# Start-up rework: first three groups gathered straight from the clamped id array, constant fills moved from GpSimd to the Vector engine, semaphore counts adjusted

A Trainium2 kernel in raw Bass, reviewed for correctness before it was run.

## The reference

~~~python
import numpy as np
import jax
import jax.numpy as jnp
def _softmax(x, axis=-1):
    return jax.nn.softmax(x, axis=axis)
def _gelu(x):
    return jax.nn.gelu(x, approximate=True)
def _silu(x):
    return jax.nn.silu(x)
def _sigmoid(x):
    return jax.nn.sigmoid(x)
def _layernorm(x, axis=-1, eps=1e-05):
    m = jnp.mean(x, axis=axis, keepdims=True)
    v = jnp.var(x, axis=axis, keepdims=True)
    return (x - m) / jnp.sqrt(v + eps)
def _scatter_add(tgt, idx, src, axis=0):
    return tgt.at[idx].add(src)
def _segment_sum(src, seg, n):
    return jax.ops.segment_sum(src, seg, n)
kernel_name = 'mk_lm_tower_d1_tok_ids256_r4_a9478b'
def setup_inputs(seed: int=0):
    np.random.seed(seed)
    _w = jnp.asarray
    def _rec_inputs():
        import jax
        import jax.numpy as jnp
        _rk = jax.random.key(seed)
        x = jax.random.randint(jax.random.fold_in(_rk, 1), (128, 128), 0, 100001, jnp.int32)
        return x
    x = _rec_inputs()
    def _L0_tok_setup():
        import jax, jax.numpy as jnp
        import numpy as np
        NUM_ITEMS = 25000
        D = 64
        FOURIER_DIM = 64
        VISIT_DIM = 24
        RESIDUAL_SCALE = 0.1
        LN_EPS = 1e-05
        def _layer_norm(x, gamma, beta):
            mu = jnp.mean(x, axis=-1, keepdims=True)
            var = jnp.mean(jnp.square(x - mu), axis=-1, keepdims=True)
            return (x - mu) * jax.lax.rsqrt(var + LN_EPS) * gamma + beta
        key = jax.random.key(seed)
        ks = jax.random.split(key, 12)
        item_ids = jax.random.randint(ks[0], (128, 512), 0, NUM_ITEMS + 1)
        emb_table = 0.02 * jax.random.normal(ks[1], (NUM_ITEMS + 1, D), dtype=jnp.float32)
        emb_table = emb_table.at[0].set(0.0)
        geo_table = jax.random.normal(ks[2], (NUM_ITEMS + 1, FOURIER_DIM), dtype=jnp.float32)
        visit_table = jax.random.uniform(ks[3], (NUM_ITEMS + 1, VISIT_DIM), dtype=jnp.float32)
        def xavier(k, fan_in, fan_out):
            lim = np.sqrt(6.0 / (fan_in + fan_out))
            return jax.random.uniform(k, (fan_in, fan_out), jnp.float32, -lim, lim)
        w_item = xavier(ks[4], D, D)
        b_item = jnp.zeros((D,), jnp.float32)
        w_geo = xavier(ks[5], FOURIER_DIM, D)
        b_geo = jnp.zeros((D,), jnp.float32)
        w_visit = xavier(ks[6], VISIT_DIM, D)
        b_visit = jnp.zeros((D,), jnp.float32)
        w_fuse = xavier(ks[7], 3 * D, D)
        b_fuse = jnp.zeros((D,), jnp.float32)
        ln_gamma = jnp.ones((D,), jnp.float32)
        ln_beta = jnp.zeros((D,), jnp.float32)
        return dict(item_ids=item_ids, emb_table=emb_table, geo_table=geo_table, visit_table=visit_table, w_item=w_item, b_item=b_item, w_geo=w_geo, b_geo=b_geo, w_visit=w_visit, b_visit=b_visit, w_fuse=w_fuse, b_fuse=b_fuse, ln_gamma=ln_gamma, ln_beta=ln_beta)
    _L0_tok_all = _L0_tok_setup()
    _L0_tok_in = {k: v for k, v in _L0_tok_all.items() if k in ('emb_table', 'geo_table', 'visit_table', 'w_item', 'b_item', 'w_geo', 'b_geo', 'w_visit', 'b_visit', 'w_fuse', 'b_fuse', 'ln_gamma', 'ln_beta')}
    del _L0_tok_all
    def _L0_attn_setup():
        import jax, jax.numpy as jnp
        import numpy as np
        DIM = 64
        HEADS = 4
        HEAD_DIM = DIM // HEADS
        SCALE = HEAD_DIM ** (-0.5)
        key = jax.random.key(seed)
        ks = jax.random.split(key, 9)
        B, N, C = (2, 1024, DIM)
        x = jax.random.normal(ks[0], (B, N, C), dtype=jnp.float32)
        lim = np.sqrt(6.0 / (C + C)).astype(np.float32)
        def w(k):
            return jax.random.uniform(k, (C, C), dtype=jnp.float32, minval=-lim, maxval=lim)
        return {'x': x, 'Wq': w(ks[1]), 'bq': jnp.zeros((C,), jnp.float32), 'Wk': w(ks[2]), 'bk': jnp.zeros((C,), jnp.float32), 'Wv': w(ks[3]), 'bv': jnp.zeros((C,), jnp.float32), 'Wo': w(ks[4]), 'bo': jnp.zeros((C,), jnp.float32)}
    _L0_attn_all = _L0_attn_setup()
    _L0_attn_in = {k: v for k, v in _L0_attn_all.items() if k in ('Wq', 'bq', 'Wk', 'bk', 'Wv', 'bv', 'Wo', 'bo')}
    del _L0_attn_all
    def _L0_ffn_setup():
        import jax, jax.numpy as jnp
        import numpy as np
        B, S, D = (8, 1024, 64)
        H = 4 * D
        CAPACITY = 0.5
        key = jax.random.key(seed)
        ks = jax.random.split(key, 6)
        x = jax.random.normal(ks[0], (B, S, D), dtype=jnp.float32)
        attention_mask = jnp.zeros((B, 1, 1, S), dtype=jnp.float32)
        wr = jax.random.normal(ks[1], (D, 1), dtype=jnp.float32) * 0.02
        br = jnp.zeros((1,), dtype=jnp.float32)
        w1 = jax.random.normal(ks[2], (D, H), dtype=jnp.float32) * 0.02
        b1 = jnp.zeros((H,), dtype=jnp.float32)
        w2 = jax.random.normal(ks[3], (H, D), dtype=jnp.float32) * 0.02
        b2 = jnp.zeros((D,), dtype=jnp.float32)
        return {'x': x, 'attention_mask': attention_mask, 'wr': wr, 'br': br, 'w1': w1, 'b1': b1, 'w2': w2, 'b2': b2}
    _L0_ffn_all = _L0_ffn_setup()
    _L0_ffn_in = {k: v for k, v in _L0_ffn_all.items() if k in ('attention_mask', 'wr', 'br', 'w1', 'b1', 'w2', 'b2')}
    del _L0_ffn_all
    return {'x': x, 'L0_tok_emb_table': _L0_tok_in['emb_table'], 'L0_tok_geo_table': _L0_tok_in['geo_table'], 'L0_tok_visit_table': _L0_tok_in['visit_table'], 'L0_tok_w_item': _L0_tok_in['w_item'], 'L0_tok_b_item': _L0_tok_in['b_item'], 'L0_tok_w_geo': _L0_tok_in['w_geo'], 'L0_tok_b_geo': _L0_tok_in['b_geo'], 'L0_tok_w_visit': _L0_tok_in['w_visit'], 'L0_tok_b_visit': _L0_tok_in['b_visit'], 'L0_tok_w_fuse': _L0_tok_in['w_fuse'], 'L0_tok_b_fuse': _L0_tok_in['b_fuse'], 'L0_tok_ln_gamma': _L0_tok_in['ln_gamma'], 'L0_tok_ln_beta': _L0_tok_in['ln_beta'], 'L0_attn_Wq': _L0_attn_in['Wq'], 'L0_attn_bq': _L0_attn_in['bq'], 'L0_attn_Wk': _L0_attn_in['Wk'], 'L0_attn_bk': _L0_attn_in['bk'], 'L0_attn_Wv': _L0_attn_in['Wv'], 'L0_attn_bv': _L0_attn_in['bv'], 'L0_attn_Wo': _L0_attn_in['Wo'], 'L0_attn_bo': _L0_attn_in['bo'], 'L0_ffn_attention_mask': _L0_ffn_in['attention_mask'], 'L0_ffn_wr': _L0_ffn_in['wr'], 'L0_ffn_br': _L0_ffn_in['br'], 'L0_ffn_w1': _L0_ffn_in['w1'], 'L0_ffn_b1': _L0_ffn_in['b1'], 'L0_ffn_w2': _L0_ffn_in['w2'], 'L0_ffn_b2': _L0_ffn_in['b2']}
def reference(x, L0_tok_emb_table, L0_tok_geo_table, L0_tok_visit_table, L0_tok_w_item, L0_tok_b_item, L0_tok_w_geo, L0_tok_b_geo, L0_tok_w_visit, L0_tok_b_visit, L0_tok_w_fuse, L0_tok_b_fuse, L0_tok_ln_gamma, L0_tok_ln_beta, L0_attn_Wq, L0_attn_bq, L0_attn_Wk, L0_attn_bk, L0_attn_Wv, L0_attn_bv, L0_attn_Wo, L0_attn_bo, L0_ffn_attention_mask, L0_ffn_wr, L0_ffn_br, L0_ffn_w1, L0_ffn_b1, L0_ffn_w2, L0_ffn_b2):
    import jax
    import jax.numpy as jnp
    def _L0_tok_ref(item_ids, emb_table, geo_table, visit_table, w_item, b_item, w_geo, b_geo, w_visit, b_visit, w_fuse, b_fuse, ln_gamma, ln_beta):
        import jax, jax.numpy as jnp
        import numpy as np
        NUM_ITEMS = 25000
        D = 64
        FOURIER_DIM = 64
        VISIT_DIM = 24
        RESIDUAL_SCALE = 0.1
        LN_EPS = 1e-05
        def _layer_norm(x, gamma, beta):
            mu = jnp.mean(x, axis=-1, keepdims=True)
            var = jnp.mean(jnp.square(x - mu), axis=-1, keepdims=True)
            return (x - mu) * jax.lax.rsqrt(var + LN_EPS) * gamma + beta
        gelu = lambda x: jax.nn.gelu(x, approximate=False)
        safe_ids = jnp.clip(item_ids, 0, emb_table.shape[0] - 1)
        item_emb = emb_table[safe_ids]
        fourier_feat = geo_table[safe_ids]
        visit_feat = visit_table[safe_ids]
        item_h = gelu(item_emb @ w_item + b_item)
        geo_h = gelu(fourier_feat @ w_geo + b_geo)
        visit_h = gelu(visit_feat @ w_visit + b_visit)
        cat = jnp.concatenate([item_h, geo_h, visit_h], axis=-1)
        fused = _layer_norm(gelu(cat @ w_fuse + b_fuse), ln_gamma, ln_beta)
        valid_mask = (item_ids != 0)[..., None].astype(fused.dtype)
        fused = fused * valid_mask
        return item_emb + RESIDUAL_SCALE * fused
    def _L0_attn_ref(x, Wq, bq, Wk, bk, Wv, bv, Wo, bo):
        import jax, jax.numpy as jnp
        import numpy as np
        DIM = 64
        HEADS = 4
        HEAD_DIM = DIM // HEADS
        SCALE = HEAD_DIM ** (-0.5)
        B, N, C = x.shape
        x = jnp.clip(x, -10000.0, 10000.0)
        def heads(t):
            return t.reshape(B, N, HEADS, HEAD_DIM).transpose(0, 2, 1, 3)
        q = heads((x @ Wq.T + bq).astype(jnp.float32))
        k = heads((x @ Wk.T + bk).astype(jnp.float32))
        v = heads((x @ Wv.T + bv).astype(jnp.float32))
        attn = jnp.einsum('bhnd,bhmd->bhnm', q, k) * SCALE
        attn = jax.nn.softmax(attn, axis=-1)
        out = jnp.einsum('bhnm,bhmd->bhnd', attn, v)
        out = out.transpose(0, 2, 1, 3).reshape(B, N, C)
        out = out.astype(jnp.bfloat16).astype(jnp.float32)
        return out @ Wo.T + bo
    def _L0_ffn_ref(x, attention_mask, wr, br, w1, b1, w2, b2):
        import jax, jax.numpy as jnp
        import numpy as np
        B, S, D = (8, 1024, 64)
        H = 4 * D
        CAPACITY = 0.5
        b, s, d = x.shape
        weights = (jnp.einsum('bsd,do->bso', x, wr) + br)[..., 0]
        k = max(1, int(CAPACITY * s))
        kk = k - 1 if k > 1 else 1
        _, idx = jax.lax.top_k(weights, k)
        sel_idx = idx[:, :kk]
        sel = jnp.take_along_axis(x, sel_idx[:, :, None], axis=1)
        h = jax.nn.gelu(jnp.einsum('bkd,dh->bkh', sel, w1) + b1)
        y = jnp.einsum('bkh,hd->bkd', h, w2) + b2
        w_sel = jnp.take_along_axis(weights, sel_idx, axis=1)
        y = y * w_sel[..., None]
        batch_idx = jnp.arange(b)[:, None]
        processed = jnp.zeros_like(x).at[batch_idx, sel_idx].set(y)
        return processed + x
    h = _L0_tok_ref(x, L0_tok_emb_table, L0_tok_geo_table, L0_tok_visit_table, L0_tok_w_item, L0_tok_b_item, L0_tok_w_geo, L0_tok_b_geo, L0_tok_w_visit, L0_tok_b_visit, L0_tok_w_fuse, L0_tok_b_fuse, L0_tok_ln_gamma, L0_tok_ln_beta)
    h = h + _L0_attn_ref(_layernorm(h, axis=-1), L0_attn_Wq, L0_attn_bq, L0_attn_Wk, L0_attn_bk, L0_attn_Wv, L0_attn_bv, L0_attn_Wo, L0_attn_bo)
    h = h + _L0_ffn_ref(_layernorm(h, axis=-1), L0_ffn_attention_mask, L0_ffn_wr, L0_ffn_br, L0_ffn_w1, L0_ffn_b1, L0_ffn_w2, L0_ffn_b2)
    return h
_drawn_inputs = setup_inputs
def setup_inputs(seed=0):
    import zlib
    import numpy as np
    out = dict(_drawn_inputs(seed))
    spreads = {'L0_tok_b_item': (0.0, 0.1),
     'L0_tok_b_geo': (0.0, 0.1),
     'L0_tok_b_visit': (0.0, 0.1),
     'L0_tok_b_fuse': (0.0, 0.1),
     'L0_tok_ln_gamma': (1.0, 0.2),
     'L0_tok_ln_beta': (0.0, 0.1),
     'L0_attn_bq': (0.0, 0.652),
     'L0_attn_bk': (0.0, 0.8),
     'L0_attn_bv': (0.0, 0.1),
     'L0_attn_bo': (0.0, 0.1),
     'L0_ffn_b1': (0.0, 0.8),
     'L0_ffn_b2': (0.0, 0.8)}
    factors = {'L0_tok_w_item': 2.709, 'L0_ffn_wr': 8.0, 'L0_ffn_w1': 8.0, 'L0_ffn_w2': 8.0}
    for name, (base, spread) in spreads.items():
        noise = np.random.default_rng([zlib.crc32(name.encode()), seed]).standard_normal(out[name].shape)
        drawn = base * np.exp(spread * noise) if base else spread * noise
        out[name] = jnp.asarray(drawn.astype(out[name].dtype))
    for name, factor in factors.items():
        out[name] = (out[name] * factor).astype(out[name].dtype)
    return out
~~~

## The kernel before

This version passed the check below.

Parts that the change does not touch are left out, as marked.

~~~python
from contextlib import ExitStack
import concourse.bass as bass
from concourse import mybir
F32 = mybir.dt.float32
F32R = mybir.dt.float32r
BF16 = mybir.dt.bfloat16
I32 = mybir.dt.int32
ALU = mybir.AluOpType
ACT = mybir.ActivationFunctionType
AX = mybir.AxisListType.X
P = 128
D = 64
VD = 24
FEAT = 2 * D + VD
HEADS = 4
HD = D // HEADS
VC = 32
HID = 4 * D
GB = 4
NG = P // GB
GT = GB * P
ROW = P // HEADS
KEEP = P // 2 - 1
LN_EPS = 1e-5
SCALE = HD ** -0.5
LOWEST = -3.0e38
FIRST = 4
TAIL = P - GB * 4
PARTS = ((0, TAIL), (TAIL, P))
DVE_SUMS = ((0, 16), (16, 8), (24, 8), (32, 8), (40, 8), (48, 8), (TAIL, 8), (P - GB, GB))
POOL_SUMS = ((56, 8), (64, 8), (72, 8), (80, 8), (88, 8), (96, 8), (104, 8), (TAIL + 8, 4))
ACT_SCALES = (1, 2, 3)
STORES = "PPPDDPPPPDDDDPDD"
_COLS = [
# ... lines 35 to 44 left out
PACKED = _at
def build(nc, ids, table, turned, packed, out):
    with ExitStack() as ctx:
        def sb(name, shape, dt=F32):
            return ctx.enter_context(nc.sbuf_tensor(name, shape, dt))
        def sem(name):
            return ctx.enter_context(nc.semaphore(name))
# ... lines 52 to 60 left out
        ids_sb = sb("ids_sb", [P, P], I32)
        idx_all = sb("idx_all", [P, P], I32)
        valid = sb("valid", [P, P])
        R = sb("R", [P, P, D])
        Y = sb("Y", [P, P, D])
        W = sb("W", [P, P])
        idx = [sb(f"idx{p}", [P, GB], I32) for p in range(2)]
        G = [sb(f"G{p}", [P, GB + 1, FEAT]) for p in range(2)]
        gv = sb("gv", [P, GB, VD])
# ... lines 70 to 78 left out
        rm1 = sb("rm1", [P, GB])
        minus_half = sb("minus_half", [P, GB])
        c1 = sb("c1", [P, GB, D])
        t1 = sb("t1", [P, GB, D])
# ... lines 83 to 90 left out
        V = [sb(f"V{p}", [P, GB, HEADS, VC]) for p in range(2)]
        neg_max = sb("neg_max", [P, P])
        max_t = sb("max_t", [GB * HEADS, P])
        prob = sb("prob", [P, GB, HEADS, P])
# ... lines 95 to 113 left out
        psum = ctx.enter_context(nc.psum_tensor("psum", [P, 8, 512], F32))
# ... lines 115 to 117 left out
        consts_ready = sem("consts_ready")
        zeros_ready = sem("zeros_ready")
        ids_ready = sem("ids_ready")
        gathered = [sem(f"gathered{p}") for p in range(2)]
        S = {n: sem(n) for n in (
            "idx_ready", "gv_ready", "gt_ready", "vt_ready", "gt_out", "vt_out", "ig_ready",
            "vi_ready",
            "cat_ready", "catv_ready", "fu_ready", "fused_ready", "ft_ready",
            "st1_ready", "mv1_ready", "ve1_ready", "rs1_ready", "rm1_ready", "c1_ready", "t1_ready", "s1_ready", "c2_ready", "c3_ready",
            "u0_ready", "u_ready", "h1_ready", "st2_ready", "mv2_ready",
            "ve2_ready", "rs2_ready", "x2_ready",
            "xt_ready", "x2t_ready", "q_ready", "k_ready", "v_ready",
# ... lines 130 to 142 left out
        passed = sem("passed")
        def wait(eng, name, per, g, k=None, alone=False):
            k = per if k is None else k
            if type(g) is int:
# ... lines 147 to 150 left out
            eng.wait_ge(S[name], g * per + k)
            if alone and type(g) is not int:
                eng.sem_inc(passed, 1)
        def ends(eng, name, per, g, k=None, alone=False):
            if type(g) is int:
                wait(eng, name, per, g, k, alone)
        def on(g):
            return type(g) is not int or 0 <= g < NG
        def of(tile, g):
            return tile[:, bass.ds(g * GB, GB)]
        def pipeline(eng, step, ahead=2):
            turns = (NG - ahead - FIRST) // 2
            for i in range(-2, FIRST):
                step(i, i % 2, i // 2)
            with eng.Fori(0, turns) as t:
                for odd in range(2):
                    step(t * 2 + (FIRST + odd), odd, t + FIRST // 2)
            for i in range(FIRST + 2 * turns, NG - 2):
                step(i, i % 2, i // 2)
        def late(i):
            return type(i) is int and i >= NG
        def filling(i):
            return type(i) is int and i < 0
        def ffn_bank(d):
            return 1 if late(d + 1) else 6
        Q_BANKS, K_BANKS = (3, 4), (1, 2)
        def two_banks(banks, part=0):
            first, last = banks
            return psum[:, first:last + 1, part * 2 * P:(part + 1) * 2 * P]
        def by_row(tile):
            return tile.rearrange("p (r n) -> p r n", r=2)
        def slot(s):
            at = s % 2 * 2 + s // 2
            return slice(at * P, (at + 1) * P), at
        def wo_bank(e):
            return bank[3] if late(e + 1) else bank[6]
        def items(tile):
            apart = 2 * FEAT + D
            pairs = tile.rearrange("p b f -> p (b f)")[:, 0:2 * apart].rearrange(
                "p (j r) -> p j r", j=2)
            return pairs[:, :, 0:2 * FEAT].rearrange("p j (b f) -> p j b f", b=2)[:, :, :, 0:D]
        def in_pairs(tile):
            return tile[:, :, :].rearrange("p (j b) d -> p j b d", j=2)
        block = ctx.enter_context(nc.Block())
        @block.sync
        def _(sp):
            sp.dma_start(ids_sb[:, :], ids).then_inc(ids_in, 16)
            sp.dma_start(wt[:, :], packed).then_inc(consts_in, 16)
            sp.wait_ge(zeros_ready, 3)
            def step(i, odd, half):
                c = i
                if on(c):
                    wait(sp, "max_t_ready", 1, c)
                    sp.dma_start(q_s[odd][HD:P:ROW, :].rearrange("h (b q) -> h b q", b=GB),
                                 max_t[:, :]).then_inc(S["max_row_in"], 16)
            pipeline(sp, step)
            step(NG - 2, 0, NG // 2 - 1)
            step(NG - 1, 1, NG // 2 - 1)
            def store(first, count):
                sp.dma_start(out[first:first + count, :, :].rearrange("b t d -> t b d"),
                             R[:, first:first + count, :]).then_inc(stored, 16)
            n_dve = n_pool = 0
            for who in STORES:
                if who == "D":
                    sp.wait_ge(summed, n_dve + 1)
                    store(*DVE_SUMS[n_dve])
                    n_dve += 1
                else:
                    sp.wait_ge(pool_summed, n_pool + 1)
                    store(*POOL_SUMS[n_pool])
                    n_pool += 1
            sp.wait_ge(stored, 16 * len(STORES))
        @block.gpsimd
        def _(pool):
            def fetch(g, par):
                wait(pool, "idx_ready", 1, g, alone=True)
                wait(pool, "gt_ready", 1, g - 2, alone=True)
                wait(pool, "gv_ready", 1, g - 2, alone=True)
                wait(pool, "u_ready", 1, g - 2, alone=True)
                for b in range(GB):
                    pool.indirect_dma_start(
                        G[par][:, b, :], None, turned if b >= 2 else table,
                        bass.IndirectOffsetOnAxis(ap=idx[par][:, b:b + 1], axis=0),
                    ).then_inc(gathered[par], 16)
            def rstd(ve, rs, src, dst, g):
                wait(pool, src, 1, g, alone=True)
                pool.tensor_tensor(rs[:, :], ve[:, :], minus_half[:, :], ALU.pow
                                   ).then_inc(S[dst], 1)
            def base(g, par):
                wait(pool, "h1_ready", 1, g - 1, alone=True)
                pool.tensor_tensor(
                    u0[:, :, :], of(valid, g).unsqueeze(2).to_broadcast([P, GB, D]),
                    b_tenth[:, :].unsqueeze(1).to_broadcast([P, GB, D]), ALU.mult
                ).then_inc(S["u0_ready"], 1)
                wait(pool, "u0_ready", 1, g, alone=True)
                pool.tensor_tensor(in_pairs(u), in_pairs(u0), items(G[par][:, :, :]), ALU.add
                                   ).then_inc(S["u_ready"], 1)
            def visit(g, par, g_half):
                pool.wait_ge(gathered[par], g_half * 64 + 64)
                wait(pool, "vt_ready", 1, g - 1, alone=True)
                pool.tensor_copy(gv[:, :, :], G[par][:, 0:GB, 2 * D:FEAT]).then_inc(S["gv_ready"], 1)
            pool.wait_ge(ids_ready, 2)
            fetch(0, 0)
            pool.memset(minus_half[:, :], -0.5)
            pool.memset(neg_max[:, :], 0.0)
            pool.memset(o[:, :, :], 0.0).then_inc(zeros_ready, 1)
            pool.wait_ge(zeros_ready, 1)
            pool.memset(o[:, :, D:D + 1], 1.0).then_inc(zeros_ready, 1)
            for p in range(2):
                pool.memset(V[p][:, :, :, HD + 1:VC], 0.0)
                last = pool.memset(V[p][:, :, :, HD:HD + 1], 1.0)
            last.then_inc(zeros_ready, 1)
            visit(0, 0, 0)
            pool.wait_ge(consts_ready, 1)
            base(0, 0)
            def add_routed(n):
                first, count = POOL_SUMS[n]
                part = slice(first, first + count)
                pool.tensor_tensor(Y[:, part, :], Y[:, part, :],
                                   coef[:, part].unsqueeze(2).to_broadcast([P, count, D]),
                                   ALU.mult).then_inc(pool_scaled, 1)
                pool.wait_ge(pool_scaled, n + 1)
                pool.tensor_tensor(R[:, part, :], R[:, part, :], Y[:, part, :], ALU.add
                                   ).then_inc(pool_summed, 1)
            def weighted(d):
                wait(pool, "x3_ready", 1, d, alone=True)
                wait(pool, "w_ready", 1, d - 1, alone=True)
                pool.tensor_tensor(xw[:, :, :], x3[:, :, :],
                                   w["wr"].unsqueeze(1).to_broadcast([P, GB, D]), ALU.mult
                                   ).then_inc(S["xw_ready"], 1)
            def add_x3(d):
                wait(pool, "x3_ready", 1, d, alone=True)
                pool.tensor_tensor(of(R, d), of(R, d), x3[:, :, :], ALU.add
                                   ).then_inc(S["r_ready"], 1)
            def step(i, odd, half):
                a, d, nxt = i + 2, i - 2, i + 3
                if on(d):
                    rstd(ve3, rs3, "ve3_ready", "rs3_ready", d)
                if on(nxt):
                    fetch(nxt, 1 - odd)
                if on(a):
                    rstd(ve1, rs1, "ve1_ready", "rs1_ready", a)
                if on(nxt):
                    visit(nxt, 1 - odd, half + 1 + odd)
                if on(d):
                    weighted(d)
                if on(d):
                    add_x3(d)
                if on(nxt):
                    base(nxt, 1 - odd)
                if on(a):
                    rstd(ve2, rs2, "ve2_ready", "rs2_ready", a)
            pipeline(pool, step, ahead=3)
            rstd(ve3, rs3, "ve3_ready", "rs3_ready", NG - 4)
            weighted(NG - 4)
            add_x3(NG - 4)
            rstd(ve3, rs3, "ve3_ready", "rs3_ready", NG - 3)
            weighted(NG - 3)
            add_x3(NG - 3)
            pool.wait_ge(coef_ready, 1)
            wait(pool, "y_ready", 1, TAIL // GB - 1)
            add_routed(0)
            rstd(ve3, rs3, "ve3_ready", "rs3_ready", NG - 2)
            weighted(NG - 2)
            add_x3(NG - 2)
            add_routed(1)
            add_routed(2)
            rstd(ve3, rs3, "ve3_ready", "rs3_ready", NG - 1)
            weighted(NG - 1)
            add_x3(NG - 1)
            add_routed(3)
            add_routed(4)
            add_routed(5)
            add_routed(6)
            pool.wait_ge(coef_ready, 2)
            wait(pool, "y_ready", 1, NG - 2)
            add_routed(7)
        @block.scalar
        def _(act):
            def scale_routed(n):
                act.wait_ge(coef_ready, 1)
                wait(act, "y_ready", 1, TAIL // GB - 1)
                first, count = DVE_SUMS[n]
                for q in range(first, first + count):
                    last = act.activation(Y[:, q, :], Y[:, q, :], ACT.Copy, scale=coef[:, q:q + 1])
                last.then_inc(act_scaled, 1)
            act.wait_ge(consts_ready, 1)
            act.wait_ge(zeros_ready, 3)
            act.activation(table_for[0:1, 2:3], ident[0:1, 0:1], ACT.Gelu)
            def exponentials(c, h):
                ends(act, "pv_ready", 1, c - 1)
                wait(act, "st_ready", HEADS, c, h + 1)
                act.activation(prob[:, :, h, :], bank[h].rearrange("p (b q) -> p b q", b=GB),
                               ACT.Exp, scale=SCALE).then_inc(S["prob_ready"], 1)
            def hidden(d, m):
                ends(act, "f2_ready", 1, d - 1)
                wait(act, "f1_ready", 4, d)
                act.activation(by_row(hid[:, m, :]), two_banks((ffn_bank(d), ffn_bank(d) + 1), m),
                               ACT.Gelu_apprx_tanh, bias=w["b_1"][:, m:m + 1]
                               ).then_inc(S["hid_ready"], 1)
            def gathered_out(a):
                wait(act, "gt_ready", 1, a)
                act.activation(ig_in[:, :], bank[4][:, :], ACT.Copy).then_inc(S["gt_out"], 1)
            def visits_out(a):
                wait(act, "vt_ready", 1, a)
                act.activation(vi_in[0:GB * VD, :], bank[5][0:GB * VD, 0:P], ACT.Copy
                               ).then_inc(S["vt_out"], 1)
            def item_geo(a):
                wait(act, "ig_ready", 1, a)
                act.activation(by_row(cat[:, :]), two_banks((6, 7)), ACT.Gelu, bias=w["b_ig"]
                               ).then_inc(S["cat_ready"], 1)
            def visit(a):
                wait(act, "vi_ready", 1, a)
                act.activation(catv[:, :], bank[4][:, 0:2 * P], ACT.Gelu, bias=w["b_vi"]
                               ).then_inc(S["catv_ready"], 1)
            def values_out(e):
                wait(act, "pv_ready", 1, e)
                act.activation(pv_t[:, :], bank[5][:, :], ACT.Copy
                               ).then_inc(S["pvt_out"], 1)
            def x2_out(b):
                wait(act, "xt_ready", 1, b)
                ends(act, "v_ready", 1, b - 1)
                act.activation(x2t[:, :], bank[4][:, 0:2 * P], ACT.Copy).then_inc(S["x2t_ready"], 1)
            def fuse(a):
# ... lines 375 to 442 left out
            queries_out(NG - 1, 0)
            hidden(NG - 4, 0)
            hidden(NG - 4, 1)
            exponentials(NG - 2, 2)
            exponentials(NG - 2, 3)
            exponentials(NG - 2, 0)
            exponentials(NG - 2, 1)
            x3_out(NG - 3)
            values_out(NG - 2)
            load_for_ffn()
            maxima_out(NG - 1)
            hidden(NG - 3, 0)
            hidden(NG - 3, 1)
            load_for_exp()
            exponentials(NG - 1, 0)
            exponentials(NG - 1, 1)
            exponentials(NG - 1, 2)
            exponentials(NG - 1, 3)
            values_out(NG - 1)
            x3_out(NG - 2)
            load_for_ffn()
            hidden(NG - 2, 0)
            hidden(NG - 2, 1)
            scale_routed(1)
            x3_out(NG - 1)
            scale_routed(2)
            hidden(NG - 1, 0)
            hidden(NG - 1, 1)
            scale_routed(3)
        @block.vector
        def _(dve):
            dve.wait_ge(ids_in, 16)
            dve.tensor_scalar(idx_all[:, :], ids_sb[:, :], 0, 25000, ALU.max, ALU.min
                              ).then_inc(ids_ready, 1)
            dve.tensor_scalar(valid[:, :], ids_sb[:, :], 0, None, ALU.not_equal
                              ).then_inc(ids_ready, 1)
            dve.wait_ge(ids_ready, 2)
            dve.tensor_copy(idx[0][:, :], of(idx_all, 0)).then_inc(S["idx_ready"], 1)
            dve.memset(ones[:, :], 1.0)
            dve.wait_ge(consts_in, 16)
            dve.tensor_copy(wo_part[:, 0, :], w["w_o"])
            dve.tensor_copy(ident_bf[:, :], ident)
            dve.tensor_scalar(g_tenth[:, :], w["gamma"], 0.1, None, ALU.mult)
            dve.tensor_scalar(b_tenth[:, :], w["beta"], 0.1, None, ALU.mult
                              ).then_inc(vector_step, 1)
            dve.wait_ge(vector_step, 1)
            dve.tensor_tensor(wo_rest[:, 0, :], w["w_o"], wo_part[:, 0, :], ALU.subtract
                              ).then_inc(vector_step, 1)
            dve.wait_ge(vector_step, 2)
            dve.tensor_copy(wo_part[:, 1, :], wo_rest[:, 0, :]).then_inc(vector_step, 1)
            dve.wait_ge(vector_step, 3)
            dve.tensor_tensor(wo_rest[:, 1, :], wo_rest[:, 0, :], wo_part[:, 1, :], ALU.subtract
                              ).then_inc(vector_step, 1)
            dve.wait_ge(vector_step, 4)
            dve.tensor_copy(wo_part[:, 2, :], wo_rest[:, 1, :]).then_inc(consts_ready, 1)
            setup_steps = 4
            dve.wait_ge(consts_ready, 1)
            dve.wait_ge(zeros_ready, 3)
            def stats(src, st, done, g):
                for b in range(GB):
                    last = dve.bn_stats(st[:, b, :], src(b))
                last.then_inc(S[done], 1)
            def means(st, mv, st_done, mv_done, g):
                wait(dve, st_done, 1, g, alone=True)
                for b in range(GB):
                    last = dve.bn_aggr(mv[:, b, :], st[:, b, :])
                last.then_inc(S[mv_done], 1)
            def variances(mv, ve, mv_done, ve_done, g):
                wait(dve, mv_done, 1, g)
                dve.tensor_scalar(ve[:, :], mv[:, :, 1], LN_EPS, None, ALU.add
                                  ).then_inc(S[ve_done], 1)
            def over_features(column):
                return column.unsqueeze(2).to_broadcast([P, GB, D])
            def center(dst, src, mv, done, g):
                wait(dve, "mv" + done[1:], 1, g)
                dve.tensor_tensor(dst[:, :, :], src, over_features(mv[:, :, 0]), ALU.subtract
                                  ).then_inc(S[done], 1)
            def scale(dst, src, rs, done):
                dve.tensor_tensor(dst[:, :, :], src[:, :, :], over_features(rs[:, :]), ALU.mult
                                  ).then_inc(S[done], 1)
            def kept(g):
                return lambda s: R[:, bass.ds(g * GB + s, 1), :].rearrange("p b d -> p (b d)")
            ft = bank[5][:, 0:GB * D].rearrange("p (b d) -> p b d", b=GB)
            n = [setup_steps]
            def done(ins):
                n[0] += 1
                ins.then_inc(vector_step, 1)
                dve.wait_ge(vector_step, n[0])
            def take_weights(part):
                rows = slice(0, PARTS[part][1] - PARTS[part][0])
                dve.wait_ge(wT_ready, part + 1)
                done(dve.tensor_scalar(wt_rank[rows, :], bank[4 * (1 - part)][rows, 0:P],
                                       w["br"][rows, :], None, ALU.add))
            def rounds(part, r0, r1):
# ... lines 537 to 557 left out
            def take_coef(part):
                dve.wait_ge(cT_ready, part + 1)
                first, end = PARTS[part]
                dve.tensor_copy(coef[:, first:end], bank[4][:, 0:end - first]
                                ).then_inc(coef_ready, 1)
                dve.wait_ge(coef_ready, part + 1)
            def add_routed(n):
                first, count = DVE_SUMS[n]
                part = slice(first, first + count)
                if n in ACT_SCALES:
                    dve.wait_ge(act_scaled, ACT_SCALES.index(n) + 1)
# ... lines 569 to 575 left out
            def ffn_out(d):
                wait(dve, "f2_ready", 1, d)
                dve.tensor_tensor(
                    of(Y, d), bank[ffn_bank(d) + 1][:, 0:GB * D].rearrange("p (b d) -> p b d", b=GB),
                    w["b2"].unsqueeze(1).to_broadcast([P, GB, D]), ALU.add
                ).then_inc(S["y_ready"], 1)
            def residual(d):
                wait(dve, "wo_ready", 1, d)
                dve.tensor_tensor(of(R, d), of(R, d),
                                  wo_bank(d)[:, 0:GB * D].rearrange("p (b d) -> p b d", b=GB),
                                  ALU.add).then_inc(S["h2_ready"], 1)
            def maxima(c, heads):
                for h in heads:
                    wait(dve, "s_ready", HEADS, c, h + 1)
                    dve.tensor_reduce(neg_max[:, GB * h:GB * h + GB],
                                      bank[h].rearrange("p (b k) -> p b k", b=GB),
                                      AX, ALU.max, negate=True).then_inc(S["max_ready"], 1)
            pv = bank[5][:, :].rearrange("p (b h d) -> p b h d", b=GB, h=HEADS)
            def next_indices(n, odd):
                dve.tensor_copy(idx[1 - odd][:, :], of(idx_all, n)
                                ).then_inc(S["idx_ready"], 1)
            def norm2(b):
                wait(dve, "rs2_ready", 1, b)
# ... lines 599 to 607 left out
            def sums(e):
                wait(dve, "pb_ready", 1, e)
                dve.reciprocal(rsum[:, :, :], pv[:, :, :, HD]).then_inc(S["rsum_ready"], 1)
            def divide(e):
                wait(dve, "rsum_ready", 1, e)
                ends(dve, "ot_ready", 1, e - 1)
                dve.tensor_tensor(
                    o[:, :, 0:D].rearrange("p b (h d) -> p b h d", h=HEADS), pv[:, :, :, 0:HD],
                    rsum[:, :, :].unsqueeze(3).to_broadcast([P, GB, HEADS, HD]), ALU.mult
                ).then_inc(S["o_ready"], 1)
            def keys_out(b, odd):
# ... lines 619 to 625 left out
                                ).then_inc(S["o_t_ready"], 1)
            def with_gamma(a):
                wait(dve, "c1_ready", 1, a)
                dve.tensor_tensor(t1[:, :, :], c1[:, :, :],
                                  g_tenth[:, :].unsqueeze(1).to_broadcast([P, GB, D]), ALU.mult
                                  ).then_inc(S["t1_ready"], 1)
            def v_out(b, odd):
                wait(dve, "v_ready", 1, b)
                ends(dve, "pv_ready", 1, b - 2)
                dve.tensor_tensor(
                    V[1 - odd][:, :, :, 0:HD],
                    bank[4][:, 0:GB * D].rearrange("p (b h d) -> p b h d", b=GB, h=HEADS),
                    w["bv"].rearrange("p (h d) -> p h d", h=HEADS).unsqueeze(1).to_broadcast(
                        [P, GB, HEADS, HD]), ALU.add).then_inc(S["v_out"], 1)
            def masked(a):
                wait(dve, "t1_ready", 1, a, alone=True)
                ends(dve, "u_ready", 1, a)
                wait(dve, "rs1_ready", 1, a, alone=True)
                dve.tensor_tensor(rm1[:, :], rs1[:, :], of(valid, a), ALU.mult
                                  ).then_inc(S["rm1_ready"], 1)
            def norm1(a):
                wait(dve, "rm1_ready", 1, a, alone=True)
                scale(s1, t1, rm1, "s1_ready")
            def rows(a):
                wait(dve, "s1_ready", 1, a)
                dve.tensor_tensor(of(R, a), s1[:, :, :], u[:, :, :], ALU.add
                                  ).then_inc(S["h1_ready"], 1)
            def sums3(e):
                wait(dve, "h2_ready", 1, e, alone=True)
                stats(kept(e), st3, "st3_ready", e)
            def route(d):
                wait(dve, "xw_ready", 1, d)
                dve.tensor_reduce(of(W, d), xw[:, :, :], AX, ALU.add
                                  ).then_inc(S["w_ready"], 1)
            def step(i, odd, half):
                a, b, c, e, d = i + 2, i + 1, i, i - 1, i - 2
                if on(i + 3):
                    next_indices(i + 3, odd)
                if on(d):
                    center(c3, of(R, d), mv3, "c3_ready", d)
                if on(b):
                    norm2(b)
                if on(d):
                    norm3(d)
                if on(c):
                    maxima(c, (1,))
                if on(e):
                    sums(e)
                if on(e):
                    divide(e)
                if on(b):
                    keys_out(b, odd)
                if on(e):
                    attention_out(e)
                if on(a):
                    wait(dve, "ft_ready", 1, a, alone=True)
                    stats(lambda s: ft[:, s, :], st1, "st1_ready", a)
                if on(a):
                    means(st1, mv1, "st1_ready", "mv1_ready", a)
                if on(a):
                    variances(mv1, ve1, "mv1_ready", "ve1_ready", a)
                if on(a):
                    center(c1, ft, mv1, "c1_ready", a)
                if on(a):
                    with_gamma(a)
                if on(b):
                    v_out(b, odd)
                if on(a):
                    masked(a)
                if on(a):
                    norm1(a)
                if on(e):
                    residual(e)
# ... lines 699 to 702 left out
                if on(a):
                    wait(dve, "h1_ready", 1, a, alone=True)
                    stats(kept(a), st2, "st2_ready", a)
                if on(e):
# ... lines 707 to 719 left out
                if on(a):
                    center(c2, of(R, a), mv2, "c2_ready", a)
                if on(b):
                    maxima(b, (3,))
# ... lines 724 to 726 left out
            take_weights(0)
            center(c3, of(R, NG - 4), mv3, "c3_ready", NG - 4)
            norm2(NG - 1)
            norm3(NG - 4)
# ... lines 731 to 741 left out
            variances(mv3, ve3, "mv3_ready", "ve3_ready", NG - 3)
            center(c3, of(R, NG - 3), mv3, "c3_ready", NG - 3)
            route(NG - 4)
            rounds(0, 4, 6)
# ... lines 746 to 755 left out
            variances(mv3, ve3, "mv3_ready", "ve3_ready", NG - 2)
            center(c3, of(R, NG - 2), mv3, "c3_ready", NG - 2)
            ffn_out(NG - 3)
            route(NG - 3)
# ... lines 760 to 762 left out
            divide(NG - 1)
            attention_out(NG - 1)
            route(NG - 2)
            residual(NG - 1)
            sums3(NG - 1)
            means(st3, mv3, "st3_ready", "mv3_ready", NG - 1)
            variances(mv3, ve3, "mv3_ready", "ve3_ready", NG - 1)
            center(c3, of(R, NG - 1), mv3, "c3_ready", NG - 1)
            wait(dve, "r_ready", 1, TAIL // GB - 1)
            add_routed(0)
            norm3(NG - 1)
            ffn_out(NG - 2)
            route(NG - 1)
            add_routed(1)
            take_weights(1)
            rounds(1, 0, KEEP // 8)
            select(1)
            ffn_out(NG - 1)
            add_routed(2)
            take_coef(1)
            add_routed(3)
            add_routed(4)
            add_routed(5)
            wait(dve, "r_ready", 1, NG - 1)
            add_routed(6)
            wait(dve, "y_ready", 1, NG - 1)
            add_routed(7)
        @block.tensor
        def _(pe):
            mm = nc.tensor.matmul
            def keep_busy(columns):
                mm(bank[0][:, 0:columns], ident, wt[:, 0:columns], start=True, stop=True)
            pe.wait_ge(consts_in, 16)
            for n in range(3):
                keep_busy(4 * P)
            pe.wait_ge(consts_ready, 1)
            pe.wait_ge(zeros_ready, 3)
            def attention_t(e):
                wait(pe, "o_ready", 1, e)
                wait(pe, "max_t_ready", 1, e + 1)
                for s in range(GB):
                    last = mm(bank[0][:, s * D:(s + 1) * D].bitcast(BF16),
                              o[:, s, :], ident_bf[:, :], start=True, stop=True,
                              is_transpose=True)
                last.then_inc(S["ot_ready"], 1)
            def project(e):
                wait(pe, "o_t_ready", 1, e)
                if late(e + 1):
                    ends(pe, "prob_ready", GB, e)
                else:
                    wait(pe, "hid_ready", 2, e - 1)
                for s in range(GB):
                    for n in range(3):
                        last = mm(wo_bank(e)[:, s * D:(s + 1) * D],
                                  o_t[0:D + 1, s * P:(s + 1) * P], wo_part[0:D + 1, n, :],
                                  start=(n == 0), stop=(n == 2))
                last.then_inc(S["wo_ready"], 1)
            def ffn_second(d):
                wait(pe, "hid_ready", 2, d)
                for s in range(GB):
                    for m in range(2):
                        last = mm(bank[ffn_bank(d) + 1][:, s * D:(s + 1) * D],
                                  hid[:, m, slot(s)[0]], w["w_2"][:, m * D:(m + 1) * D],
                                  start=(m == 0), stop=(m == 1))
                last.then_inc(S["f2_ready"], 1)
            def weights_t(part):
                first, end = PARTS[part]
                wait(pe, "w_ready", 1, end // GB - 1)
                wait(pe, "v_out", 1, NG - 2 + part)
                mm(bank[4 * (1 - part)][0:end - first, 0:P], W[:, first:end], ident,
                   start=True, stop=True, is_transpose=True).then_inc(wT_ready, 1)
            def coefficients(part):
                rows = slice(0, PARTS[part][1] - PARTS[part][0])
# ... lines 836 to 838 left out
            def values(odd):
                for s in range(GB):
                    for h in range(HEADS):
                        last = mm(bank[5][h * VC:(h + 1) * VC, s * P:(s + 1) * P],
                                  V[1 - odd][:, s, h, :], prob[:, slot(s)[1], h, :],
                                  start=True, stop=True, tile_position=(0, h * VC))
                last.then_inc(S["pv_ready"], 1)
            def values_back(e):
# ... lines 847 to 859 left out
            def gathered_t(a, odd, half):
                pe.wait_ge(gathered[odd], (half + 1) * 64 + 64)
                wait(pe, "v_out", 1, a - 2)
                for s in range(GB):
                    last = mm(bank[4][:, s * P:(s + 1) * P], G[odd][:, s, 0:2 * D], ident,
                              start=True, stop=True, is_transpose=True)
                last.then_inc(S["gt_ready"], 1)
            def visits_t(a):
                wait(pe, "gv_ready", 1, a)
# ... lines 869 to 883 left out
            def item_geo(a):
                wait(pe, "gt_out", 1, a, alone=True)
                wait(pe, "h2_ready", 1, a - 4, alone=True)
                wait(pe, "y_ready", 1, a - 5, alone=True)
                for n in range(2):
                    for r in range(2):
# ... lines 890 to 932 left out
            def maxima_t(c):
                wait(pe, "max_ready", GB, c)
                mm(bank[0][:, 0:P], neg_max[:, :], ident, start=True, stop=True,
                   is_transpose=True).then_inc(S["mt_ready"], 1)
            def queries(b):
# ... lines 938 to 981 left out
            def step(i, odd, half):
# ... lines 983 to 985 left out
                if on(a):
                    visits_t(a)
                if filling(i):
                    keep_busy(2 * P)
                if on(c):
# ... lines 991 to 993 left out
                if on(a):
                    visit(a)
                if filling(i):
                    keep_busy(2 * P)
                if on(e):
                    values_of(e, odd)
                if on(a):
                    fuse(a)
                if filling(i):
                    keep_busy(2 * P)
                if on(b):
# ... lines 1005 to 1017 left out
                if on(a):
                    fused_t(a)
                if filling(i):
                    keep_busy(2 * P)
                if on(d):
# ... lines 1023 to 1070 left out
def kernel(x, L0_tok_emb_table, L0_tok_geo_table, L0_tok_visit_table, L0_tok_w_item,
# ... lines 1072 to 1080 left out
    def per_head(wt):
        wide = np.zeros((wt.shape[0], HEADS, ROW), np.float32)
        wide[:, :, :HD] = wt.reshape(wt.shape[0], HEADS, HD)
        return wide.reshape(wt.shape[0], P)
    for n, src in (("w_q", L0_attn_Wq), ("w_k", L0_attn_Wk)):
# ... lines 1086 to 1107 left out
    c["b_1"][:, 0], c["b_1"][:, 1] = np.asarray(L0_ffn_b1)[:P], np.asarray(L0_ffn_b1)[P:]
    c["b_k"][HD::ROW] = 1.0
    arrays = {
        "ids": np.ascontiguousarray(np.asarray(x).T),
        "table": np.concatenate([np.asarray(L0_tok_emb_table), np.asarray(L0_tok_geo_table),
                                 np.asarray(L0_tok_visit_table)], axis=1),
        "turned": np.concatenate([np.asarray(L0_tok_geo_table), np.asarray(L0_tok_emb_table),
                                  np.asarray(L0_tok_visit_table)], axis=1),
        "packed": np.concatenate([c[n] for n, _ in _COLS], axis=1),
    }
    nc = bacc.Bacc("TRN2", target_bir_lowering=False, num_devices=1)
    args = [nc.dram_tensor(n, a.shape, mybir.dt.from_np(a.dtype), kind="ExternalInput").ap()
            for n, a in arrays.items()]
    out = nc.dram_tensor("out", (P, P, D), F32, kind="ExternalOutput").ap()
# ... lines 1122 to 1125 left out
~~~

## The change

The change shortens the kernel's fill phase. GpSimd issues the gathers for groups 0 and 1 as soon as the clamped ids exist, taking offsets directly from `idx_all`, and gathers group 2 once G[0] has been consumed. The small `idx` buffers are then used only from group 3 on. The constant fills of `minus_half`, `neg_max`, `o` and `V` move to the Vector engine, which is otherwise waiting for the packed weights, so GpSimd is free to generate descriptors.

~~~diff
--- before.py
+++ after.py
@@ -195,9 +195,9 @@
         @block.sync
         def _(sp):
             sp.dma_start(ids_sb[:, :], ids).then_inc(ids_in, 16)
             sp.dma_start(wt[:, :], packed).then_inc(consts_in, 16)
-            sp.wait_ge(zeros_ready, 3)
+            sp.wait_ge(zeros_ready, 2)
             def step(i, odd, half):
                 c = i
                 if on(c):
                     wait(sp, "max_t_ready", 1, c)
@@ -222,16 +222,19 @@
             sp.wait_ge(stored, 16 * len(STORES))
         @block.gpsimd
         def _(pool):
             def fetch(g, par):
-                wait(pool, "idx_ready", 1, g, alone=True)
+                wait(pool, "idx_ready", 1, g - 3, alone=True)
                 wait(pool, "gt_ready", 1, g - 2, alone=True)
                 wait(pool, "gv_ready", 1, g - 2, alone=True)
                 wait(pool, "u_ready", 1, g - 2, alone=True)
+                gather(idx[par], 0, par)
+            def gather(indices, first, par):
                 for b in range(GB):
                     pool.indirect_dma_start(
                         G[par][:, b, :], None, turned if b >= 2 else table,
-                        bass.IndirectOffsetOnAxis(ap=idx[par][:, b:b + 1], axis=0),
+                        bass.IndirectOffsetOnAxis(
+                            ap=indices[:, first + b:first + b + 1], axis=0),
                     ).then_inc(gathered[par], 16)
             def rstd(ve, rs, src, dst, g):
                 wait(pool, src, 1, g, alone=True)
                 pool.tensor_tensor(rs[:, :], ve[:, :], minus_half[:, :], ALU.pow
@@ -249,21 +252,16 @@
                 pool.wait_ge(gathered[par], g_half * 64 + 64)
                 wait(pool, "vt_ready", 1, g - 1, alone=True)
                 pool.tensor_copy(gv[:, :, :], G[par][:, 0:GB, 2 * D:FEAT]).then_inc(S["gv_ready"], 1)
             pool.wait_ge(ids_ready, 2)
-            fetch(0, 0)
-            pool.memset(minus_half[:, :], -0.5)
-            pool.memset(neg_max[:, :], 0.0)
-            pool.memset(o[:, :, :], 0.0).then_inc(zeros_ready, 1)
-            pool.wait_ge(zeros_ready, 1)
-            pool.memset(o[:, :, D:D + 1], 1.0).then_inc(zeros_ready, 1)
-            for p in range(2):
-                pool.memset(V[p][:, :, :, HD + 1:VC], 0.0)
-                last = pool.memset(V[p][:, :, :, HD:HD + 1], 1.0)
-            last.then_inc(zeros_ready, 1)
+            gather(idx_all, 0, 0)
+            gather(idx_all, GB, 1)
             visit(0, 0, 0)
             pool.wait_ge(consts_ready, 1)
             base(0, 0)
+            wait(pool, "gt_ready", 1, 0)
+            wait(pool, "u_ready", 1, 0)
+            gather(idx_all, 2 * GB, 0)
             def add_routed(n):
                 first, count = POOL_SUMS[n]
                 part = slice(first, first + count)
                 pool.tensor_tensor(Y[:, part, :], Y[:, part, :],
@@ -285,9 +283,9 @@
             def step(i, odd, half):
                 a, d, nxt = i + 2, i - 2, i + 3
                 if on(d):
                     rstd(ve3, rs3, "ve3_ready", "rs3_ready", d)
-                if on(nxt):
+                if on(nxt) and not filling(i):
                     fetch(nxt, 1 - odd)
                 if on(a):
                     rstd(ve1, rs1, "ve1_ready", "rs1_ready", a)
                 if on(nxt):
@@ -334,9 +332,8 @@
                 for q in range(first, first + count):
                     last = act.activation(Y[:, q, :], Y[:, q, :], ACT.Copy, scale=coef[:, q:q + 1])
                 last.then_inc(act_scaled, 1)
             act.wait_ge(consts_ready, 1)
-            act.wait_ge(zeros_ready, 3)
             act.activation(table_for[0:1, 2:3], ident[0:1, 0:1], ACT.Gelu)
             def exponentials(c, h):
                 ends(act, "pv_ready", 1, c - 1)
                 wait(act, "st_ready", HEADS, c, h + 1)
@@ -475,11 +472,17 @@
             dve.tensor_scalar(idx_all[:, :], ids_sb[:, :], 0, 25000, ALU.max, ALU.min
                               ).then_inc(ids_ready, 1)
             dve.tensor_scalar(valid[:, :], ids_sb[:, :], 0, None, ALU.not_equal
                               ).then_inc(ids_ready, 1)
-            dve.wait_ge(ids_ready, 2)
-            dve.tensor_copy(idx[0][:, :], of(idx_all, 0)).then_inc(S["idx_ready"], 1)
             dve.memset(ones[:, :], 1.0)
+            dve.memset(minus_half[:, :], -0.5)
+            dve.memset(neg_max[:, :], 0.0)
+            dve.memset(o[:, :, :], 0.0).then_inc(zeros_ready, 1)
+            for p in range(2):
+                dve.memset(V[p][:, :, :, HD + 1:VC], 0.0)
+                dve.memset(V[p][:, :, :, HD:HD + 1], 1.0)
+            dve.wait_ge(zeros_ready, 1)
+            dve.memset(o[:, :, D:D + 1], 1.0).then_inc(zeros_ready, 1)
             dve.wait_ge(consts_in, 16)
             dve.tensor_copy(wo_part[:, 0, :], w["w_o"])
             dve.tensor_copy(ident_bf[:, :], ident)
             dve.tensor_scalar(g_tenth[:, :], w["gamma"], 0.1, None, ALU.mult)
@@ -496,9 +499,9 @@
             dve.wait_ge(vector_step, 4)
             dve.tensor_copy(wo_part[:, 2, :], wo_rest[:, 1, :]).then_inc(consts_ready, 1)
             setup_steps = 4
             dve.wait_ge(consts_ready, 1)
-            dve.wait_ge(zeros_ready, 3)
+            dve.wait_ge(zeros_ready, 2)
             def stats(src, st, done, g):
                 for b in range(GB):
                     last = dve.bn_stats(st[:, b, :], src(b))
                 last.then_inc(S[done], 1)
@@ -658,9 +661,9 @@
                 dve.tensor_reduce(of(W, d), xw[:, :, :], AX, ALU.add
                                   ).then_inc(S["w_ready"], 1)
             def step(i, odd, half):
                 a, b, c, e, d = i + 2, i + 1, i, i - 1, i - 2
-                if on(i + 3):
+                if on(i + 3) and not filling(i):
                     next_indices(i + 3, odd)
                 if on(d):
                     center(c3, of(R, d), mv3, "c3_ready", d)
                 if on(b):
@@ -795,9 +798,9 @@
             pe.wait_ge(consts_in, 16)
             for n in range(3):
                 keep_busy(4 * P)
             pe.wait_ge(consts_ready, 1)
-            pe.wait_ge(zeros_ready, 3)
+            pe.wait_ge(zeros_ready, 2)
             def attention_t(e):
                 wait(pe, "o_ready", 1, e)
                 wait(pe, "max_t_ready", 1, e + 1)
                 for s in range(GB):
~~~

## The check

The check is the build for the chip, then a run in the instruction-level simulator with its race detector on. The run must end, and the outputs must be finite and agree with the reference within bounds. The ways it can end:

A. it passes
B. a data race: two accesses to the same memory (SBUF, PSUM or DRAM) that nothing orders, a PSUM bank conflict among them
C. a semaphore race: a wait that different increments can meet, or an increment or clear that is not ordered with a wait and can change what the wait sees
D. deadlock or hang: instructions wait on each other for ever, whether the build finds the cycle, the simulator stops, or the run times out
E. NaN or inf turns up in an output or on the way
F. wrong values: finite, but they differ from the reference by more than the check allows
G. a read of memory that was never written or still holds another tile's data, or an access out of bounds
H. the build refuses the kernel: no space, an operand or instruction that the hardware rules do not allow, or a check of the builder such as low-precision accumulation
I. the chip stops the program with an error

## The review, before the run

**G[0] reuse (least trusted place).** `gather(idx_all, 2 * GB, 0)` overwrites G[0]. `fetch` names three readers: `gt_ready` (PE transposes), `gv_ready` (visit copy) and `u_ready` (base add). The new code waits only on `gt_ready` and `u_ready`.
- The missing `gv_ready` belongs to `visit(0, 0, 0)`, a Pool copy issued before `base(0, 0)`, whose last instruction raises `u_ready`.
- Each Q7 core finishes its share of one instruction before starting the next. Completion of the add on all cores therefore implies completion of the copy.
- The old version passed while relying on the same rule: `minus_half` and most `V` memsets had no increment of their own and were covered by a later Pool increment.
- The write after gather 0's own write is covered by the `gathered[0] >= 64` wait in `visit`.

**`gathered` counts.** Gather 0 brings `gathered[0]` to 64 and gather 2 to 128. Gather 1 brings `gathered[1]` to 64 and `fetch(3, 1)` to 128.
- The waiters at 64 are `visit` and `gathered_t`. At i=-2 and i=-1 half is -1, so `gathered_t` asks for 64.
- Both waiters on `gathered[0]` have passed before gather 2 is issued, because `gt_ready` follows PE's wait. No wait can be met by a mixture of two gathers.

**`idx_ready` counts.** The Vector engine skips n=1 and n=2, so n=3 raises the count to 1. `fetch(3)` waits on g-3=0, which is 1; in general `fetch(g)` waits for g-2, and n=g is increment g-2. The Fori steps use the same expression. Both sides skip on the same `filling(i)`.

**`idx` buffers.** n=3 writes idx[1] and n=4 writes idx[0], both for the first time. n=5 rewrites idx[1] in step 2. By then step 1 has waited on `ft_ready` for group 3, which PE produces only after that gather landed.

**`idx_all` and `valid`.** Pool waits `ids_ready >= 2` before gathering. The Vector engine's own wait is gone. Its first read of `valid` is in `masked(0)`, after `rs1_ready` from Pool, which itself passed `ids_ready`. Its first read of `idx_all` is in step 0, later still. Slices 0:4, 4:8 and 8:12 are groups 0, 1 and 2, and parities 0, 1, 0 match the step code.

**Constant fills.** `zeros_ready` now gets two increments, and SP, PE and Vector wait for 2.
- The ones column of `o` is written after `dve.wait_ge(zeros_ready, 1)`, so it cannot pass the zero fill.
- The `V` fills sit before the second increment. Columns 16, 17:32 and the later 0:16 are disjoint.
- `minus_half` reaches Pool through `consts_ready` and again through `ve1_ready`.
- ACT dropped its wait, but `consts_ready` is raised on Vector after every fill.
- `neg_max` and `o` are rewritten by Vector only after `zeros_ready >= 2`.

**Order lost with the removed waits.** `fetch(2)` used to wait for the start of Vector step -1, which indirectly held back PE's `gathered_t(2)`. That call still waits `v_out(0)`. `v_out(0)` follows `norm2(0)`, hence `rs2_ready(0)`, hence all of Pool step -2, so bank 4 and its readers stay ordered. Pool's `rs1` overwrite waits `ve1_ready(1)`, after `masked(0)`. `gv` waits `vt_ready`, and `u0`/`u` wait `h1_ready`.

**Deadlock.** Pool now blocks on `gt_ready(0)` before its first step. PE needs only the weights, `consts_ready`, `zeros_ready` and gather 0 for that, and Vector reaches both signals without Pool.

**Descriptors.** Up to eight gathers can now be outstanding rather than four. At 128 rows each this is about 64 data descriptors per engine, small against the carveout described in the Trainium skill's debugging-hangs page.

**Build and numerics.** MEMSET on Vector over these patterns is ordinary, and `v_out` already writes a four-dimensional `V` slice there. The arithmetic is unchanged, and no buffer loses its initialisation.

Chances: A 91%, B 4%, C 1%, D 1.5%, E 0.5%, F 0.5%, G 0.5%, H 0.5%, I 0.5%.

Forecast: A.

## The result

The version passed the check. It also gave the right result on a Trainium2 chip.

## An earlier try

An earlier version of this change deadlocked:

~~~text
DeadlockException: Deadlock detected!
simulate(): machine quiescent with 26 timeline(s) still parked — deadlock:
  core 0 I-1000: parked on DeviceAcquire { device: Engine { engine: DVE, component: WAIT_STAGE }, role: OTHER, parts: DeviceParts { mask: 65535, mode: 0 } }
  core 0 I-1001: parked on DeviceAcquire { device: Engine { engine: DVE, component: WAIT_STAGE }, role: OTHER, parts: DeviceParts { mask: 65535, mode: 0 } }
  core 0 I-1002: parked on DeviceAcquire { device: Engine { engine: DVE, component: WAIT_STAGE }, role: OTHER, parts: DeviceParts { mask: 65535, mode: 0 } }
  core 0 I-1004: parked on DeviceAcquire { device: Engine { engine: DVE, component: WAIT_STAGE }, role: OTHER, parts: DeviceParts { mask: 65535, mode: 0 } }
  core 0 I-1005: parked on DeviceAcquire { device: Engine { engine: DVE, component: WAIT_STAGE }, role: OTHER, parts: DeviceParts { mask: 65535, mode: 0 } }
  core 0 I-1006: parked on DeviceAcquire { device: Engine { engine: DVE, component: WAIT_STAGE }, role: OTHER, parts: DeviceParts { mask: 65535, mode: 0 } }
[cut]
~~~

From that version to this one:

~~~diff
--- before.py
+++ after.py
@@ -253,18 +253,19 @@
                 wait(pool, "vt_ready", 1, g - 1, alone=True)
                 pool.tensor_copy(gv[:, :, :], G[par][:, 0:GB, 2 * D:FEAT]).then_inc(S["gv_ready"], 1)
             pool.wait_ge(ids_ready, 2)
             gather(idx_all, 0, 0)
             gather(idx_all, GB, 1)
             visit(0, 0, 0)
             pool.wait_ge(consts_ready, 1)
             base(0, 0)
             wait(pool, "gt_ready", 1, 0)
+            wait(pool, "u_ready", 1, 0)
             gather(idx_all, 2 * GB, 0)
             def add_routed(n):
                 first, count = POOL_SUMS[n]
                 part = slice(first, first + count)
                 pool.tensor_tensor(Y[:, part, :], Y[:, part, :],
                                    coef[:, part].unsqueeze(2).to_broadcast([P, count, D]),
                                    ALU.mult).then_inc(pool_scaled, 1)
                 pool.wait_ge(pool_scaled, n + 1)
                 pool.tensor_tensor(R[:, part, :], R[:, part, :], Y[:, part, :], ALU.add
@@ -792,19 +793,19 @@
         @block.tensor
         def _(pe):
             mm = nc.tensor.matmul
             def keep_busy(columns):
                 mm(bank[0][:, 0:columns], ident, wt[:, 0:columns], start=True, stop=True)
             pe.wait_ge(consts_in, 16)
             for n in range(3):
                 keep_busy(4 * P)
             pe.wait_ge(consts_ready, 1)
-            pe.wait_ge(zeros_ready, 3)
+            pe.wait_ge(zeros_ready, 2)
             def attention_t(e):
                 wait(pe, "o_ready", 1, e)
                 wait(pe, "max_t_ready", 1, e + 1)
                 for s in range(GB):
                     last = mm(bank[0][:, s * D:(s + 1) * D].bitcast(BF16),
                               o[:, s, :], ident_bf[:, :], start=True, stop=True,
                               is_transpose=True)
                 last.then_inc(S["ot_ready"], 1)
             def project(e):
~~~

## Which parts matter

Each of these was run through the same check:

- the change without its part at lines 199 to 226 (from `sp.wait_ge(zeros_ready, 3)`) of the kernel before: deadlocked ("DeadlockException: Deadlock detected! / simulate(): machine quiescent with 16 timeline(s) still parked — deadlock: /   core 0 I-1112: parked on SemWait { wait: SyncWait { sync_type: semaphore, id: 142, ant_name: Some("v_ready"), wait_mode: sem_ge_imm, wait_value: Some(2), wait_reg: None }, receive_overhead_ns: 7 }")
- the change without its part at lines 253 to 266 (from `fetch(0, 0)`) of the kernel before: read memory that it had not written, or went out of bounds ("RuntimeError: Attempt to read data for sbuf tensor idx0 (id: 19) accessed memory that's uninitialized")
- the change without its part at lines 479 to 500 (from `dve.wait_ge(ids_ready, 2)`) of the kernel before: deadlocked ("DeadlockException: Deadlock detected! / simulate(): machine quiescent with 15 timeline(s) still parked — deadlock: /   core 0 I-151: parked on SemWait { wait: SyncWait { sync_type: semaphore, id: 109, ant_name: Some("gt_ready"), wait_mode: sem_ge_imm, wait_value: Some(1), wait_reg: None }, receive_overhead_ns: 8 }")

## Why

**Reuse of G[0].** The first gather into G[0] has three readers: the `gv` copy in `visit(0, 0, 0)`, the PE transposes, and the add in `base(0, 0)`. The gather for group 2 overwrites it.
- `wait(pool, "gt_ready", 1, 0)` closes the PE reads.
- `wait(pool, "u_ready", 1, 0)` closes the add.
- The copy has no wait of its own here. Pool issues it before the add, and each Q7 core works through its instructions in order, so completion of the add on all cores covers it.

The earlier try lacked the `u_ready` wait. `gt_ready` does not imply it: PE's path to that signal never touches `u`. That slip would leave the gather's write to G[0] with no wait for the add's read of it. No printed run shows it alone: the earlier try ended in a deadlock.

**`zeros_ready`.** Pool used to raise it three times. The Vector engine now raises it twice, after the zero fill of `o` and after the ones column. SP, PE and Vector all wait for 2.

The earlier try kept `pe.wait_ge(zeros_ready, 3)`. That wait stands before any PE transpose, and no third increment exists, so `gt_ready` never rose. Pool, in code order before its first step, waits on `gt_ready(0)`. Vector waits on `ft_ready` in its first step. The count gives this cause. The tool text is cut and shows only queued Vector instructions, and the missing `u_ready` wait was put in at the same time.

The run without the Vector part fits this dependence. Nobody raises `zeros_ready`, PE stays at its wait for 2, and the tool shows a waiter on `gt_ready` at 1, which may be Pool or ACT's `gathered_out(0)`.

**`idx_ready`.** Vector skips `next_indices` for groups 1 and 2, and the copy for group 0 is gone, so group 3 makes the first increment. `wait(pool, "idx_ready", 1, g - 3, alone=True)` asks for g - 2, which is exactly the increment of group g.

With the old `g`, `fetch(3)` would ask for 4. Pool reaches it in step 0, before `rstd(ve1, rs1, "ve1_ready", "rs1_ready", a)` for group 2. Vector's fourth increment stands at the top of its step 3, behind `masked(2)` in step 0, which needs that `rs1_ready`. By count this is a cycle.

The run that left this part out deadlocked, but it also left SP waiting for 3. Which of the two stopped it first is not settled; the `v_ready` line names one waiter, and the code that raises `v_ready` is among the lines left out above.

**Offsets.** Groups 0 to 2 read `idx_all`, which `pool.wait_ge(ids_ready, 2)` covers. Keeping `fetch(0, 0)` on Pool while Vector no longer copies group 0 reads an unwritten buffer. The run without the Pool part shows it: "Attempt to read data for sbuf tensor idx0 (id: 19) accessed memory that's uninitialized".

**`gathered`.** The group 2 gather raises `gathered[0]` from 64 to 128. Both waiters at 64, `visit(0, 0, 0)` and `gathered_t` for group 0, have passed by then, since `gt_ready` follows PE's wait.

**Constant fills.** The ones column of `o` overlaps the zero fill, and `dve.wait_ge(zeros_ready, 1)` orders the two. The `V` fills are disjoint and precede the second increment. ACT may drop its wait because `consts_ready` is raised on the same Vector queue after every fill.

**Not settled.** No run removed a single wait. Part of the body of `wait` and parts of the PE, ACT and Vector streams are left out, so their remaining orderings rest on the pass itself.

## On a chip

The printed result does not show how far the eight GpSimd cores drift apart between consecutive Pool instructions, which bears on the `gv` copy, covered here by the semaphores of later Pool instructions. The Trainium skill's GPSIMD Engine Reference says consecutive Pool instructions are no barrier between cores, though each core keeps its own order. This version did give the right result on a chip.

## The review in hindsight

The forecast was right. One needed step was to list the three readers that `fetch` names for G[0] and ask which ones the new gather still waits for: `gt_ready` and `u_ready` by a wait, `gv_ready` through "Completion of the add on all cores therefore implies completion of the copy." The earlier try lacked one of those two waits.

The count of `zeros_ready` ("SP, PE and Vector wait for 2") and of `idx_ready` ("n=g is increment g-2") closed the places where the earlier try and a run with a part left out deadlocked. The deadlock paragraph also checked that Vector reaches its signals without Pool. The printed runs show no flaw in these steps.

## What to carry to other kernels

When set-up work moves to another engine and the number of increments changes, recount every wait on that semaphore on every engine; a wait left at a count that is no longer reached never passes and can stop the whole kernel, and a wait left too low passes early. When a producer skips its first trips, shift each consumer's count by the same amount, and check that no consumer reads the buffer before a later trip fills it. When a call is replaced by its inner part, list the waits the call made and show what covers each one that was dropped.
